# A change to a kernel

A Trainium2 kernel in raw Bass. Each change is traced through the code before it is run; then its result is given, and at the end why.

## The inputs

The reference program's inputs, by name, type and shape:

~~~text
L0_attn_hidden_states: float32 [1, 1024, 256]
L0_attn_q_proj_w: float32 [3072, 256]
L0_attn_kv_a_proj_w: float32 [128, 256]
L0_attn_kv_a_ln_w: float32 [64]
L0_attn_kv_b_proj_w: float32 [4096, 64]
L0_attn_o_proj_w: float32 [256, 2048]
L0_ffn_router_weight: float32 [64, 256]
L0_ffn_gate_up_proj: float32 [64, 256, 192]
L0_ffn_down_proj: float32 [64, 96, 256]
L1_attn_w_f: float32 [256, 256]
L1_attn_w_i: float32 [256, 256]
L1_attn_w_v: float32 [256, 256]
L1_attn_w_q: float32 [256, 256]
L1_attn_w_ro: float32 [256, 256]
L1_attn_w_aux: float32 [256, 256]
L1_attn_w_up: float32 [256, 256]
L1_attn_w_gate: float32 [256, 256]
L1_attn_w_down: float32 [256, 256]
L1_attn_init_state: float32 [256]
L1_ffn_router_w: float32 [256, 8]
L1_ffn_w1: float32 [8, 256, 1024]
L1_ffn_w2: float32 [8, 512, 256]
L1_ffn_w_gate: float32 [256, 1024]
L1_ffn_w_up: float32 [256, 1024]
L1_ffn_w_down: float32 [1024, 256]
~~~

## The kernel

This version passes the check below. Parts that the changes do not touch are left out, as marked.

~~~python
import concourse.bass as bass
from concourse import mybir
from contextlib import ExitStack
P = 128
T, HID = 1024, 256
TILES = T // P
HC = HID // P
HEADS, NOPE, ROPE, VDIM, RANK = 16, 128, 64, 128, 64
QDIM = NOPE + ROPE
PAIRS = HEADS // 2
LN_EPS, RMS_EPS = 1e-5, 1e-6
BANK = 512
MASKED = -1e30
E0, TOP0, CAP, I0 = 64, 8, 128, 96
SLOTS = E0 * CAP
ROW = HID + 2 * TOP0
E1, TOP1, I1, SH = 8, 2, 512, 1024
QUAD = 4
SETS = HEADS // QUAD
GROUPS = TILES * SETS
ROWS_KEPT = 10
SHORT = 64
# ... lines 23 to 29 stand in the diff
          w_mix, router1, w1, w2, sh_gate, sh_up, sh_down, out):
    f32, f32r, bf16, i32, u32 = (mybir.dt.float32, mybir.dt.float32r, mybir.dt.bfloat16,
                                 mybir.dt.int32, mybir.dt.uint32)
    ALU, ACT, AX = mybir.AluOpType, mybir.ActivationFunctionType, mybir.AxisListType
    ctx = ExitStack()
    with ctx:
        def sb(name, shape, dt=f32):
            return ctx.enter_context(nc.sbuf_tensor(name, shape, dt))
        def sem(name):
            return ctx.enter_context(nc.semaphore(name))
        def carve(area):
            at = [0]
# ... lines 42 to 55 left out
        area3 = sb("area3", [P, 8192])
        area4 = sb("area4", [P, 6144])
        cutA2, cutA3, cutB4 = carve(area2), carve(area3), carve(area4)
        cutB3, cutC2, cutC3, cutD3, cutD4 = (carve(a) for a in (area3, area2, area3, area3, area4))
# ... lines 60 to 73 left out
        wkb = cutA3(HEADS, RANK)
# ... lines 75 to 102 left out
        root = sb("root", [P, TILES])
# ... lines 104 to 117 stand in the diff
        top_v = cutB4(TILES, TOP0)
        top_i = sb("top_i", [P, TILES, TOP0], u32)
# ... lines 120 to 135 stand in the diff
        xe = cutB3(RING, ROW)
        xeT = cutB3(2, HC, P)
        sg = cutB3(2, P)[0:I0]
        hT = cutB3(2, P)[0:I0]
# ... lines 140 to 146 stand in the diff
        x2 = cutC3(2, HID)
# ... lines 148 to 154 stand in the diff
        last_rows = area1[:, 0:TILES * TOP1 * HID].rearrange("p (t k n) -> p t k n", t=TILES, k=TOP1)
        sh_g, sh_u, sh_d = cutD4(HC, SH), cutD4(HC, SH), cutD4(SH // P, HID)
        shared = cutD3(TILES, HID)
        x3T = cutD3(HC, T)
# ... lines 159 to 181 left out
        pl1 = sb("pl1", [P, TILES + 1, E1])
# ... lines 183 to 189 left out
        owner_i = sb("owner_i", [P, BLOCKS], i32)
        sl1 = sb("sl1", [P, TILES, TOP1])
        slot1 = sb("slot1", [P, TILES, TOP1], i32)
        weight1 = sb("weight1", [P, TILES, TOP1])
# ... lines 194 to 200 stand in the diff
        misc = ctx.enter_context(nc.psum_tensor("misc_ps", [P, BANK], f32))
        acc = ctx.enter_context(nc.psum_tensor("acc_ps", [P, BANK], f32))
# ... lines 203 to 205 left out
        half = [banks[u][:, b * BANK:(b + 1) * BANK] for u in range(2) for b in range(2)]
        ld_x, ld_xT, ld_kv = (sem(n) for n in ("ld_x", "ld_xT", "ld_kv"))
        ld_head = [sem(f"ld_head{u}") for u in range(2)]
        consts, made = sem("consts"), sem("made")
        x_split, kv_ready, sq_done, keys_done, kT_ps, k_split, lat_split = (
            sem(n) for n in ("x_split", "kv_ready", "sq_done", "keys_done", "kT_ps", "k_split", "lat_split"))
        weff_ps, weff_f32, weff_split, wvo_ps, wvo_done, qT_ps, qT_done = (
            sem(n) for n in ("weff_ps", "weff_f32", "weff_split", "wvo_ps", "wvo_done", "qT_ps", "qT_done"))
        q_half, q_split, scores_ready, max_ready, probs_ready = (
            sem(n) for n in ("q_half", "q_split", "scores_ready", "max_ready", "probs_ready"))
        pT_ps, hi_done, lo_done, ctx_step, ctx_copied, rinv_done, out_ready, out_read = (
# ... lines 217 to 224 stand in the diff
        zeroed, x1T_psd, x1T_done, logits_done, logits_read, chosen_done, place_done, place_read, send_done = (
            sem(n) for n in ("zeroed", "x1T_psd", "x1T_done", "logits_done", "logits_read", "chosen_done",
# ... lines 227 to 237 stand in the diff
         ug_ready, gates_done, mid_step, z_done, r_done, lu_done, mix_ready, mix_read, x3_done) = (
            sem(n) for n in ("ld_wc", "combined", "comb_step", "x2_done", "x2T_psd",
# ... lines 240 to 247 stand in the diff
                             "ch1_done", "pl1_ready", "slots1_ready", "sent1", "tanh1", "consts1", "gs_ready",
                             "gs_silu", "hs_done", "sh_ready", "sh_read", "last_go"))
        ld_w2 = [sem(f"ld_w2_{u}") for u in range(2)]
        ld_xd = [sem(f"ld_xd{u}") for u in range(2)]
        st_yd = [sem(f"st_yd{u}") for u in range(2)]
        (xdT_ps, xdT_half, xdT_done, w1_half, w1_split, w1_used, sgd_done, hd_done, hdT_ps, hdT_done, yd_ps, yd_done,
         final_step, result_done) = (
            sem(n) for n in ("xdT_ps", "xdT_half", "xdT_done", "w1_half", "w1_split", "w1_used", "sgd_done", "hd_done", "hdT_ps", "hdT_done", "yd_ps",
                             "yd_done", "final_step", "result_done"))
        st_out = [sem(f"st_out{u}") for u in range(2)]
        rec_ps = [[half[0], half[1], half[2]], [half[3], pT[0], pT[1]]]
        passed = sem("passed")
# ... lines 260 to 266 stand in the diff
                count[0] += 1
                ins.then_inc(signal, 1)
                eng.wait_ge(signal, base + count[0])
# ... lines 270 to 275 stand in the diff
            with eng.Fori(1, TILES // 2 - 1) as i:
# ... lines 277 to 280 left out
        def before(n, end):
            return not isinstance(n, int) or n < end
# ... lines 283 to 293 left out
        def past(n, first):
            return not isinstance(n, int) or n >= first
        def hold(eng, signal, value):
            eng.wait_ge(signal, value)
            eng.sem_inc(passed, 1)
        def rank2(t):
            return TILES + (t if isinstance(t, int) and t < 2 else 2 * t - 2)
        def rank3(t):
            return TILES + (2 * t + 3 if not isinstance(t, int) or t < TILES - 2 else TILES + t)
        def tile_of(G):
            return G // SETS
# ... lines 305 to 318 left out
        for G in range(GROUPS + 1):
# ... lines 320 to 328 left out
        def seat_of(what, n):
            return (pT + half[0:3])[seats[seat(what, n)]]
# ... lines 331 to 362 left out
        def _(sp):
# ... lines 364 to 416 left out
            sp.wait_ge(x1_done, TILES)
# ... lines 418 to 423 left out
                             w1[e].rearrange("(c p) f -> p c f", p=P)).then_inc(ld_w1, 16)
# ... lines 425 to 452 stand in the diff
                    dst, src = loads_sh[t - TILES + 3]
# ... lines 454 to 456 left out
            def load_block(i, u):
                if past(i, 2):
                    sp.wait_ge(xdT_ps, i - 1)
                sp.dma_start(xd[:, u, :], xd_v[:, bass.ds(i, 1), :]).then_inc(ld_xd[u], 16)
# ... lines 461 to 488 left out
        def _(pool):
            pool.memset(ident[:], 0.0).then_inc(made, 1)
            pool.memset(causal[:], 0.0).then_inc(made, 1)
            pool.memset(minus_half[:], -0.5).then_inc(made, 1)
            pool.wait_ge(made, 3)
            pool.affine_select(out=ident[:], in_=ident[:], compare_op=ALU.not_equal, fill=1.0, base=0,
                               pattern=[[-1, P]], channel_multiplier=1).then_inc(made, 1)
            pool.affine_select(out=causal[:], in_=causal[:], compare_op=ALU.is_ge, fill=MASKED, base=0,
                               pattern=[[-1, P]], channel_multiplier=1).then_inc(made, 1)
# ... lines 498 to 520 stand in the diff
            pool.memset(cb1[:, 0, :], 0.0).then_inc(consts1, 1)
            pool.memset(tally[:], 0.0).then_inc(consts1, 1)
            pool.wait_ge(dve_step, 2)
            pool.tensor_tensor(rms[:], ms[:], minus_half[:], ALU.pow).then_inc(dve_step, 1)
            def split_q(m):
# ... lines 526 to 531 left out
                pool.tensor_tensor(q_los[m % 3], two, q_his[m % 3].bitcast(f32), ALU.subtract).then_inc(q_split, 1)
            def rstd_of(k, s=0):
                pool.wait_ge(var_done, k + 1)
# ... lines 535 to 542 stand in the diff
                    pool.wait_ge(qT_ps, HEADS - 2 + m)
                split_q(m)
            def pool_slot(G, i, n):
                if n % 2 == 0 and n // 2 + 3 < TILES * PAIRS:
                    split_q(n // 2 + 3)
                t, at = divmod(n - 2 * HEADS, HEADS)
# ... lines 549 to 557 left out
            for k in range(TOP0):
                send(TILES - 1, k)
                pool.sem_inc(last_sends, 1)
            def send_home(e, u):
                hold(pool, ye_done, e + 1)
                hold(pool, home_done, e + 2 - u % 2)
                pool.indirect_dma_start(ye_d, bass.IndirectOffsetOnAxis(home_i[:, u:u + 1], 0),
                                        ye[:, u, :], None).then_inc(moved[u], 16)
            pool.wait_ge(zeroed, 16 * ZEROINGS)
            for e in range(RING):
                send_home(e, e)
# ... lines 569 to 597 stand in the diff
                roots(t, t % 2)
# ... lines 599 to 613 left out
        def _(act):
# ... lines 615 to 621 left out
            def q_copy(h, u):
                hold(act, qT_ps, h + 1)
                act.activation(qT[:, bass.ds(h * T, T)], banks[u][:], ACT.Copy,
                               scale=float(QDIM) ** -0.5).then_inc(qT_done, 1)
# ... lines 626 to 634 left out
            def exp_probs(n):
# ... lines 636 to 644 left out
                act.activation(row_of(n)[:, 0:L], score_bank(n)[:, 0:L], ACT.Exp, bias=neg_max[:, n % 4:n % 4 + 1],
                               accum_out=rsum[:, s, k:k + 1]).then_inc(probs_ready, 1)
            def copy_hi(b):
# ... lines 648 to 650 left out
                act.activation(pT_hi[b % 3], seat_of("block", b)[:], ACT.Copy).then_inc(hi_done, 1)
            def copy_ctx(G):
# ... lines 653 to 655 left out
                act.copy(ctxT[:, G % 2, :], ctx_ps[:]).then_inc(ctx_copied, 1)
            def copy_x1T(t):
                act.wait_ge(x1T_psd, t + 1)
# ... lines 659 to 664 stand in the diff
                for place in (2 * i, 2 * i + 1):
                    if route_at(G, place) == "rows":
                        copy_x1T(tile_of(G) - 1)
                    for b in blocks_at(G - 1, place):
                        copy_hi(b)
                if i == QUAD - 1 and 0 <= G - 1 < GROUPS:
# ... lines 671 to 680 stand in the diff
                act.activation(sg[:, b, :], half[b][0:I0, 0:P], ACT.Silu).then_inc(silu_done, 1)
# ... lines 682 to 689 stand in the diff
                expert_out(e, e)
# ... lines 691 to 698 left out
            def copy_x2T(t, u):
                act.wait_ge(x2T_psd, t + 1)
# ... lines 701 to 712 stand in the diff
                (a, b, c), n = rec_ps[u], HC * P
                act.wait_ge(fi_ready, t + 1)
                if past(t, 2):
                    act.wait_ge(lu_done, t - 1)
                act.activation(forget[:, u], of(a[:, 0:n]), ACT.Tanh).then_inc(gates_done, 1)
# ... lines 718 to 725 stand in the diff
                act.activation(lgate[:, u], of(c[:, n:]), ACT.Silu).then_inc(gates_done, 1)
                read_out(t, u)
            def read_out(t, u):
                act.wait_ge(z_done, t + 1)
                if past(t, 2):
# ... lines 731 to 740 stand in the diff
                if n >= 2:
                    act.wait_ge(gs_ready, n - 1)
                for m, w in enumerate((sh_g, sh_u)):
                    act.copy(shw_hi[:, n % 2, m], w[:, :, k * P:(k + 1) * P]).then_inc(shw_half, 1)
# ... lines 745 to 835 left out
        def _(dve):
# ... lines 837 to 904 left out
            def variance(k, src, eps, s=0):
                dve.bn_stats(stats[:], src).then_inc(dve_ln, 1)
                hold(dve, dve_ln, 2 * k + 1)
                dve.bn_aggr(mv[:, s, :], stats[:]).then_inc(dve_ln, 1)
                dve.wait_ge(dve_ln, 2 * k + 2)
                dve.tensor_scalar(mv[:, s, 1:2], mv[:, s, 1:2], eps, None, ALU.add).then_inc(var_done, 1)
            def normalise(k, src, dst, s=0):
                dve.wait_ge(rstd_done, k + 1)
                return dve.tensor_scalar(dst, src, mv[:, s, 0:1], rstd[:, s:s + 1], ALU.subtract, ALU.mult)
            def layernorm(k, src, dst, eps):
                variance(k, src, eps)
                return normalise(k, src, dst)
            def attention_variance(t):
                dve.wait_ge(out_read, (t + 1) * HEADS)
# ... lines 919 to 945 stand in the diff
                else:
# ... lines 947 to 983 stand in the diff
# ... lines 984 to 988 left out
            dve.tensor_tensor(latent[:, :, RANK:], keys[:, :, 0:RANK], latent[:, :, 0:RANK].bitcast(f32),
                              ALU.subtract).then_inc(lat_split, 1)
# ... lines 991 to 993 left out
            def dve_slot(G, i, n):
                t, at = tile_of(G) - 1, (G % SETS, i)
# ... lines 996 to 1004 left out
                if routed:
                    if at == (2, 0):
                        attention_variance(t)
                    if at == (2, 2):
# ... lines 1009 to 1016 stand in the diff
# ... lines 1017 to 1034 left out
            finish_tile(TILES - 1)
# ... lines 1036 to 1052 stand in the diff
                    dve.wait_ge(gu_ready, e - 1)
                dve.tensor_copy(xeT[:, u % 2], pT[u % 2][:, 0:HID].rearrange("p (c n) -> p c n", c=HC)).then_inc(xeT_done, 1)
            def gated(e, u):
# ... lines 1056 to 1058 left out
                dve.tensor_tensor(hT[:, u % 2, :], sg[:, u % 2, :], half[u % 2][0:I0, P:2 * P], ALU.mult).then_inc(h_done, 1)
            def find_mine(e, u):
                dve.wait_ge(ld_xe[u // 2], turn(e, u))
# ... lines 1062 to 1080 stand in the diff
            find_mine(0, 0)
# ... lines 1082 to 1098 left out
            for e in range(E0 - RING, E0):
# ... lines 1100 to 1104 left out
                    find_mine(e + 2, (e + 2) % RING)
# ... lines 1106 to 1132 stand in the diff
                link(dve.scalar_tensor_tensor(value[:, u], igate[:, u], 1.0, value[:, u], ALU.add, ALU.mult))
                for c in range(HC):
                    init = init2[:, c:c + 1] if isinstance(t, int) and t == 0 else state[:, 1 - u, c, P - 1:P]
                    link(dve.tensor_tensor_scan(state[:, u, c, :], forget[:, u, c, :], value[:, u, c, :], init,
                                                ALU.mult, ALU.add))
                q = rec_ps[u][1][:, HC * P:].rearrange("p (c n) -> p c n", c=HC)
                dve.tensor_tensor(zq[:, u], state[:, u], q, ALU.mult).then_inc(z_done, 1)
# ... lines 1140 to 1144 left out
            def add_mix(t, u):
# ... lines 1146 to 1149 left out
                dve.tensor_tensor(y[:], acc[:, 0:HID], x1_flat[:, bass.ds(t * ROW, HID)], ALU.add).then_inc(mix_read, 1)
            def mix_variance(t):
                dve.wait_ge(mix_read, t + 1)
# ... lines 1153 to 1159 stand in the diff
            def step(t, u):
                if before(t, TILES - 1):
                    combine(t + 1, 1 - u)
                if past(t, 1):
# ... lines 1164 to 1170 left out
            def split_weights(n):
                k = n % SC
                dve.wait_ge(shw_half, 2 * n + 2)
                for m, w in enumerate((sh_g, sh_u)):
                    ins = dve.tensor_tensor(shw_lo[:, n % 2, m], w[:, :, k * P:(k + 1) * P],
                                            shw_hi[:, n % 2, m].bitcast(f32), ALU.subtract)
                ins.then_inc(shw_split, 1)
            def split_x3(b):
                for c in range(HC):
                    part = slice(b * BANK, (b + 1) * BANK)
# ... lines 1181 to 1195 left out
            link = chain(dve, d_step)
# ... lines 1197 to 1199 left out
            for t in range(TILES):
                ins = dve.max(tv1[:, t, :], lg1[:, t, :])
            link(ins)
            for t in range(TILES):
                ins = dve.max_index(ti1[:, t, :], tv1[:, t, :], lg1[:, t, :])
# ... lines 1205 to 1214 left out
            for m in range(3):
                onto = tally[:, m + 1, 4:, :] if m < 2 else cb1[:, 1:, :]
# ... lines 1217 to 1223 stand in the diff
            link(dve.tensor_reduce(nblk[:], blk_cmp[:], AX.X, ALU.add))
            link(dve.tensor_tensor_scan(blk_end[:], ones_e[:], nblk[:], 0.0, ALU.mult, ALU.add))
            link(dve.tensor_tensor(blk_start[:], blk_end[:], nblk[:], ALU.subtract))
            link(dve.tensor_scalar(blk_start[:], blk_start[:], float(P), None, ALU.mult))
# ... lines 1228 to 1286 left out
            def block_dve(i, u):
# ... lines 1288 to 1291 left out
                if ahead:
                    dve.sem_inc(passed, 1)
# ... lines 1294 to 1299 left out
                if not before(i, BLOCKS - 2):
# ... lines 1301 to 1307 stand in the diff
                                              (shared if t < TILES // 2 else x1)[:, t, :], ALU.mult, ALU.add))
                dve.scalar_tensor_tensor(result[:, t, :], last_rows[:, t, 1, :], weight1[:, t, 1:2], result[:, t, :],
                                         ALU.mult, ALU.add).then_inc(last_go, 1)
# ... lines 1311 to 1313 left out
            def last_shared(t):
# ... lines 1315 to 1318 left out
                done = 2 * (3 * TILES + t)
# ... lines 1320 to 1360 left out
        def _(pe):
# ... lines 1362 to 1366 left out
            def run_idle(n):
                for _ in range(n):
                    pe.matmul(misc[:, 0:P], ident[:], ident[:], start=True, stop=True)
# ... lines 1370 to 1527 left out
            run_idle(6)
            transpose_x1(TILES - 1)
            route(TILES - 1)
            pe.wait_ge(logits_read, TILES)
# ... lines 1532 to 1542 stand in the diff
                    pe.wait_ge(xeT_done, e - 1)
                for c in range(HC):
                    last = pe.transpose(pT[u % 2][:, c * P:(c + 1) * P], xe[:, u, c * P:(c + 1) * P], ident[:])
                last.then_inc(xeT_ps, 1)
            def gate_up(e, u):
                b = u % 2
                pe.wait_ge(xeT_done, e + 1)
                pe.wait_ge(ld_gu[u // 2], 2 * turn(e, u))
# ... lines 1551 to 1596 left out
            def mix(t, u):
# ... lines 1598 to 1601 left out
                for m, src in enumerate((readout, local)):
                    for c in range(HC):
                        last = pe.matmul(acc[:, 0:HID], src[:, u, c, :], wo_c[:, m, c, :], start=m + c == 0,
                                         stop=m + c == HC)
                last.then_inc(mix_ready, 1)
            pe.wait_ge(ld_wc, 32)
# ... lines 1608 to 1614 stand in the diff
            run_idle(20)
# ... lines 1616 to 1788 left out
~~~

## The check

Each version is built for the chip and then run in the instruction-level simulator with its race detector on. The run must end, and the outputs must be finite and agree with the reference within bounds. A version can fail by a data race, a semaphore race, a deadlock, NaN or inf, wrong values, a read of memory that it has not written, or a refusal by the build. The simulator fills memory that was never written with NaN and refuses most reads of bytes that still belong to an earlier tile.

## Change 1, to the kernel above

~~~diff
--- before.py
+++ after.py
@@ -23,7 +23,8 @@
 LAST_TWO = TILES * HEADS - 2 * QUAD
 BLOCKS = T * TOP1 // P + E1 - 1
 ROWS_ZEROED = SLOTS // T
-ON_DVE = 5
+EARLY = TOP0 // 2
+KEY = T * E0
 IDLE_START = 10
 ZEROINGS = ROWS_ZEROED + -(-BLOCKS * P // (T // 2))
 def build(nc, x, xT, wq, wq_ropeT, wkv_aT, kv_ln, wkv_b, woT, router0T, gate_up0, down0, w_in, init_state,
@@ -104,14 +105,15 @@
         last_eps = sb("last_eps", [P, 1])
         x1_rows = sb("x1_rows", [P, TILES, ROW])
         x1 = x1_rows[:, :, 0:HID]
-        homes, top_f = x1_rows[:, :, HID:HID + TOP0], x1_rows[:, :, HID + TOP0:]
+        top_f, first_home = x1_rows[:, :, HID:HID + TOP0], x1_rows[:, :, HID + TOP0]
+        exps = x1_rows[:, :, HID + TOP0 + 1:]
         zero_rows = area4[:, 6144 - T:]
         cutB4b = carve(area4[:, 1024:])
         router0 = sb("router0", [P, HC, E0])
         earlier = sb("earlier", [P, P], bf16)
         ones_bf = sb("ones_bf", [P, P], bf16)
         iota_e = sb("iota_e", [P, E0])
-        spare = cutB4(TILES, TOP0)
+        by_expert = cutB4(E0)
         x1T = sb("x1T", [P, HC, P])
         logits = cutB4(E0)
         left = cutB4(E0)
@@ -120,16 +122,12 @@
         chosen = sb("chosen", [P, TILES, E0], bf16)
         chosen_before = sb("chosen_before", [P, TILES, E0], bf16)
         place = cutB4(E0)
-        onehot = wkb.rearrange("p h r -> p (h r)")[:, 0:TOP0 * E0].rearrange("p (a b) -> p a b", a=TOP0)
-        placed = wkb.rearrange("p h r -> p (h r)")[:, TOP0 * E0:].rearrange("p (a b) -> p a b", a=TOP0)
-        place8 = cutB4(TILES, TOP0)
-        valid = sb("valid", [P, TILES, TOP0])
-        slot = cutB4(TILES, TOP0)
-        slot_t = sb("slot_t", [P, TOP0])
+        keys8 = sb("keys8", [P, TOP0])
+        keys_i = sb("keys_i", [P, TOP0], i32)
         RING = 8
         send_i = sb("send_i", [P, TILES, TOP0], i32)
         home_i = sb("home_i", [P, RING], i32)
-        weight = sb("weight", [P, TILES, TOP0])
+        hw = sb("hw", [P, 2, RING])
         wsum = sb("wsum", [P, TILES])
         gu_w = cutB4b(RING * HC * 2 * I0).rearrange("p (e c n) -> p e c n", e=RING, c=HC)
         dn_w = cutB4b(RING, HID)[0:I0]
@@ -140,7 +138,6 @@
         ye = cutB3(RING, HID)
         no_home = area3[:, 7168:7168 + E0]
         mine = area3[:, 7168 + E0:7168 + E0 + 4 * TOP0].rearrange("p (a e k) -> p a e k", a=2, e=2)
-        home = area3[:, 7168 + 2 * E0:7168 + 2 * E0 + 2]
         gathered = cutC2(2, TOP0, HID)
         w_c = cutC2(6, HC, HID)
         wo_c = cutC2(2, HC, HID)
@@ -148,7 +145,6 @@
         forget, igate, value, lgate, state, zq, readout, local = (cutC3(2, HC, P) for _ in range(8))
         x2T = cutC3(2, HC, P)
         y_even, y_odd = cutC3(HID), cutC3(HID)
-        y_last = cutC3(2, HID)
         init2 = sb("init2", [P, HC])
         w1_s = area1
         w2_b = area2[:, 0:2 * I1 * HID // P].rearrange("p (u c n) -> p u c n", u=2, c=I1 // P)
@@ -194,7 +190,7 @@
         result = area1[:, TILES * TOP1 * HID:TILES * (TOP1 + 1) * HID].rearrange("p (t n) -> p t n", t=TILES)
         xd_d = nc.dram_tensor("xd_d", (BLOCKS * P, HID), f32).ap()
         yd_d = nc.dram_tensor("yd_d", (BLOCKS * P, HID), f32).ap()
-        xe_d = nc.dram_tensor("xe_d", (SLOTS + T * TOP0, ROW), f32).ap()
+        xe_d = nc.dram_tensor("xe_d", (KEY, ROW), f32).ap()
         ye_d = nc.dram_tensor("ye_d", (SLOTS + T * TOP0, HID), f32).ap()
         banks = [ctx.enter_context(nc.psum_tensor(f"scores{u}", [P, 2 * BANK], f32)) for u in range(2)]
         pT = [ctx.enter_context(nc.psum_tensor(f"probsT_ps{u}", [P, BANK], f32)) for u in range(2)]
@@ -217,8 +213,8 @@
             sem(n) for n in ("pT_ps", "hi_done", "lo_done", "ctx_step", "ctx_copied", "rinv_done", "out_ready",
                              "out_read"))
         dve_w, dve_ln = sem("dve_w"), sem("dve_ln")
-        dve_step, var_done, rstd_done, x1_done, stored = (
-            sem(n) for n in ("dve_step", "var_done", "rstd_done", "x1_done", "stored"))
+        dve_step, var_done, rstd_done, x1_done = (
+            sem(n) for n in ("dve_step", "var_done", "rstd_done", "x1_done"))
         block = ctx.enter_context(nc.Block())
         rows_zeroed, homes_made, home_step, home_done = (
             sem(n) for n in ("rows_zeroed", "homes_made", "home_step", "home_done"))
@@ -227,11 +223,12 @@
                              "place_done", "place_read", "send_done"))
         sent = [sem(f"sent0_{u}") for u in range(2)]
         last_sends = sem("last_sends")
-        consts0, route_step, exp0, weight_done = (
-            sem(n) for n in ("consts0", "route_step", "exp0", "weight_done"))
+        consts0, route_step, exp_ready, exp_done, winv_done = (
+            sem(n) for n in ("consts0", "route_step", "exp_ready", "exp_done", "winv_done"))
         ld_gu = [sem(f"ld_gu{u}") for u in range(RING // 2)]
         ld_xe = [sem(f"ld_xe{u}") for u in range(RING // 2)]
         moved = [sem(f"moved{u}") for u in range(RING)]
+        sent_last = moved[0:TOP0 // 2]
         xeT_ps, xeT_done, gu_ready, silu_done, h_done, ye_ps, ye_done = (
             sem(n) for n in ("xeT_ps", "xeT_done", "gu_ready", "silu_done", "h_done", "ye_ps", "ye_done"))
         (ld_wc, combined, comb_step, x2_done, x2T_psd, x2T_done, fi_ready, vq_ready,
@@ -240,8 +237,8 @@
                              "x2T_done", "fi_ready", "vq_ready", "ug_ready", "gates_done", "mid_step", "z_done",
                              "r_done", "lu_done", "mix_ready", "mix_read", "x3_done"))
         gath = [sem(f"gath{u}") for u in range(2)]
-        gath_last = [sem(f"gath_last{u}") for u in range(2)]
-        last_weighted, last_step, last_summed = (sem(n) for n in ("last_weighted", "last_step", "last_summed"))
+        gath_early = [sem(f"gath_early{u}") for u in range(2)]
+        early_summed = sem("early_summed")
         (ld_w1, ld_sh, ld_router1, x3T_ps, x3T_done, lg1_ready, d_step, ch1_done, pl1_ready, slots1_ready,
          sent1, tanh1, consts1, gs_ready, gs_silu, hs_done, sh_ready, sh_read, last_go) = (
             sem(n) for n in ("ld_w1", "ld_sh", "ld_router1", "x3T_ps", "x3T_done", "lg1_ready", "d_step",
@@ -260,7 +257,6 @@
         root_done = sem("root_done")
         shw_half, shw_split, x3T_half, x3T_split = (sem(n) for n in ("shw_half", "shw_split", "x3T_half", "x3T_split"))
         x1_flat = x1_rows[:].rearrange("p t n -> p (t n)")
-        weight_flat = weight[:].rearrange("p t k -> p (t k)")
         def chain(eng, signal, base=0):
             count = [0]
             def link(ins):
@@ -270,6 +266,8 @@
             return link
         def turn(e, u):
             return 16 // RING * (e - u) + 16
+        def home_turn(e, u):
+            return turn(e, u) + (32 if u < len(sent_last) else 0)
         def steps_two(eng, body):
             body(0, 0)
             body(1, 1)
@@ -425,28 +423,34 @@
             load_w1(0)
             load_w1(1)
             for u in range(2):
-                sp.wait_ge(sent[u], 16 * TILES * TOP0 // 2)
+                sp.wait_ge(sent[u], 16 * (TILES - 1) * TOP0 // 2)
             for e in range(0, RING, 2):
+                sp.wait_ge(sent_last[e // 2], 32)
                 load_rows(e, e)
             with sp.Fori(1, E0 // RING) as i:
                 for u in range(0, RING, 2):
                     load_rows(RING * i + u, u)
                     load_weights(RING * i + u, u)
             homes_v = ye_d[SLOTS:, :].rearrange("(t p k) n -> t p (k n)", p=P, k=TOP0)
-            def load_results(t):
-                rows = homes_v[t].rearrange("p (k n) -> p k n", k=TOP0)
-                sp.dma_start(gathered[:, t % 2, ON_DVE:], rows[:, ON_DVE:]).then_inc(gath_last[t % 2], 16)
-                sp.dma_start(gathered[:, t % 2, 0:ON_DVE], rows[:, 0:ON_DVE]).then_inc(gath[t % 2], 16)
+            def load_results(t, part):
+                k, landed = ((slice(0, EARLY), gath_early), (slice(EARLY, TOP0), gath))[part]
+                sp.dma_start(gathered[:, t % 2, k], homes_v[t].rearrange("p (k n) -> p k n", k=TOP0)[:, k]).then_inc(
+                    landed[t % 2], 16)
             for u in range(RING):
-                sp.wait_ge(moved[u], 16 * E0 // RING)
-            load_results(0)
-            load_results(1)
+                sp.wait_ge(moved[u], home_turn(E0 - RING + u, u) - (16 if u >= EARLY else 0))
+            load_results(0, 0)
+            load_results(1, 0)
+            for u in range(EARLY, RING):
+                sp.wait_ge(moved[u], home_turn(E0 - RING + u, u))
+            load_results(0, 1)
+            load_results(1, 1)
             loads_sh = ((sh_g, sh_gate.rearrange("(c p) f -> p c f", p=P)), (sh_u, sh_up.rearrange("(c p) f -> p c f", p=P)),
                         (sh_d, sh_down.rearrange("(c p) n -> p c n", p=P)))
             for t in range(TILES):
                 sp.wait_ge(combined, t + 1)
                 if t + 2 < TILES:
-                    load_results(t + 2)
+                    load_results(t + 2, 0)
+                    load_results(t + 2, 1)
                 if t + 2 < E1:
                     load_w1(t + 2)
                 if t >= TILES - 3:
@@ -498,23 +502,23 @@
             pool.wait_ge(made, 5)
             pool.tensor_copy(ident_bf[:], ident[:]).then_inc(consts, 1)
             pool.memset(zero_rows[:], 0.0).then_inc(consts0, 1)
-            pool.memset(ones_bf[:], 1.0).then_inc(made, 1)
-            pool.memset(earlier[:], 1.0).then_inc(made, 1)
+            pool.memset(ones_bf[:], float(E0)).then_inc(made, 1)
+            pool.memset(earlier[:], float(E0)).then_inc(made, 1)
             pool.memset(chosen_before[:, 0, :], 0.0).then_inc(made, 1)
             pool.wait_ge(made, 8)
             pool.affine_select(out=earlier[:], in_=earlier[:], compare_op=ALU.is_gt, fill=0.0, base=0,
                                pattern=[[1, P]], channel_multiplier=-1).then_inc(consts0, 1)
             pool.iota(iota_e[:], pattern=[[1, E0]], base=0, channel_multiplier=0,
                       allow_small_or_imprecise_dtypes=True).then_inc(consts0, 1)
-            pool.iota(spare, pattern=[[P, TILES], [T, TOP0]], base=SLOTS, channel_multiplier=1,
-                      allow_small_or_imprecise_dtypes=True).then_inc(consts0, 1)
+            pool.wait_ge(consts0, 3)
+            pool.tensor_scalar(by_expert, iota_e[:], 1.0 - KEY, float(E0 * KEY), ALU.mult, ALU.add).then_inc(consts0, 1)
             pool.iota(iota_b[:], pattern=[[1, BLOCKS]], base=0, channel_multiplier=0,
                       allow_small_or_imprecise_dtypes=True).then_inc(consts1, 1)
             pool.iota(iota_r[:], pattern=[[P, TILES]], base=0, channel_multiplier=0,
                       allow_small_or_imprecise_dtypes=True).then_inc(consts1, 1)
             pool.memset(ones_e[:], 1.0).then_inc(consts1, 1)
             pool.memset(last_eps[:], LN_EPS).then_inc(consts1, 1)
-            pool.iota(homes, pattern=[[P * TOP0, TILES], [1, TOP0]], base=SLOTS, channel_multiplier=TOP0,
+            pool.iota(first_home, pattern=[[P * TOP0, TILES]], base=SLOTS, channel_multiplier=TOP0,
                       allow_small_or_imprecise_dtypes=True).then_inc(homes_made, 1)
             pool.iota(no_home, pattern=[[1, E0]], base=0, channel_multiplier=E0,
                       allow_small_or_imprecise_dtypes=True).then_inc(homes_made, 1)
@@ -535,8 +539,9 @@
                 pool.tensor_tensor(rstd[:, s:s + 1], mv[:, s, 1:2], minus_half[:, 0:1], ALU.pow).then_inc(rstd_done, 1)
             def send(t, k):
                 pool.wait_ge(send_done, t + 1)
-                pool.indirect_dma_start(xe_d, bass.IndirectOffsetOnAxis(send_i[:, t, k:k + 1], 0),
-                                        x1_rows[:, t, :], None).then_inc(sent[k % 2], 16)
+                pool.wait_ge(exp_done, t + 1)
+                pool.indirect_dma_start(xe_d, bass.IndirectOffsetOnAxis(send_i[:, t, k:k + 1], 0), x1_rows[:, t, :],
+                                        None).then_inc(sent[k % 2] if t < TILES - 1 else sent_last[k // 2], 16)
             for m in range(3):
                 pool.wait_ge(qT_done, 2 * m + 2)
                 if m:
@@ -569,29 +574,24 @@
             with pool.Fori(1, E0 // RING) as i:
                 for u in range(RING):
                     send_home(RING * i + u, u)
-            def add_last(t, u):
-                pool.wait_ge(last_weighted, t + 1)
-                if past(t, 2):
-                    pool.wait_ge(comb_step, ON_DVE * (t - 1))
-                for k in range(ON_DVE + 1, TOP0):
-                    onto = gathered[:, u, ON_DVE, :] if k == ON_DVE + 1 else y_last[:, u, :]
-                    if k > ON_DVE + 1:
-                        pool.wait_ge(last_step, (TOP0 - ON_DVE - 2) * t + k - ON_DVE - 1)
-                    ins = pool.tensor_tensor(y_last[:, u, :], onto, gathered[:, u, k, :], ALU.add)
-                    ins.then_inc(last_summed if k == TOP0 - 1 else last_step, 1)
+            def sum_early(t, u):
+                pool.wait_ge(gath_early[u], 8 * (t - u) + 16)
+                half_way = EARLY // 2
+                pool.tensor_tensor(gathered[:, u, half_way:EARLY], gathered[:, u, half_way:EARLY],
+                                   gathered[:, u, 0:half_way], ALU.add).then_inc(early_summed, 1)
             def finish_mix(t):
                 rstd_of(rank3(t), 1)
                 pool.wait_ge(rstd_done, rank3(t) + 1)
                 pool.tensor_scalar(x1[:, t, :], y[:], mv[:, 1, 0:1], rstd[:, 1:2], ALU.subtract,
                                    ALU.mult).then_inc(x3_done, 1)
-            add_last(0, 0)
+            sum_early(0, 0)
+            sum_early(1, 1)
             rstd_of(rank2(0), 0)
-            add_last(1, 1)
             def roots(t, u):
                 if before(t, TILES - 1):
                     rstd_of(rank2(t + 1), 0)
                 if before(t, TILES - 2):
-                    add_last(t + 2, u)
+                    sum_early(t + 2, u)
                 if past(t, 1):
                     finish_mix(t - 1)
             for t in range(TILES):
@@ -659,6 +659,9 @@
                 if t:
                     act.wait_ge(logits_done, t)
                 act.copy(x1T[:], seat_of("rows", t)[:, 0:HID].rearrange("p (c n) -> p c n", c=HC)).then_inc(x1T_done, 1)
+            def exp_choices(t):
+                act.wait_ge(exp_ready, t + 1)
+                act.activation(exps[:, t, :], top_v[:, t, 1:], ACT.Exp, accum_out=wsum[:, t:t + 1]).then_inc(exp_done, 1)
             for n in range(4):
                 exp_probs(n)
             def act_slot(G, i, n):
@@ -671,10 +674,11 @@
                     copy_ctx(G - 1)
                 for m in heads_at(n):
                     exp_probs(m)
+                if SETS + 2 <= G < GROUPS and (G % SETS, i) == (3, 3):
+                    exp_choices(tile_of(G) - 1)
             head_slots(act_slot)
             copy_x1T(TILES - 1)
-            act.wait_ge(exp0, 1)
-            act.activation(weight[:], weight[:], ACT.Exp).then_inc(exp0, 1)
+            exp_choices(TILES - 1)
             def expert_act(e, u):
                 b = u % 2
                 act.wait_ge(gu_ready, e + 1)
@@ -682,8 +686,9 @@
             def expert_out(e, u):
                 act.wait_ge(ye_ps, e + 1)
                 if past(e, RING):
-                    act.wait_ge(moved[u], turn(e, u) - 16)
-                act.copy(ye[:, u, :], half[2 + u % 2][:, 0:HID]).then_inc(ye_done, 1)
+                    act.wait_ge(moved[u], home_turn(e, u) - 16)
+                act.wait_ge(home_done, e + 2 - u % 2)
+                act.activation(ye[:, u, :], half[2 + u % 2][:, 0:HID], ACT.Copy, scale=hw[:, 0, u:u + 1]).then_inc(ye_done, 1)
             expert_act(0, 0)
             for e in range(RING):
                 expert_act(e + 1, (e + 1) % RING)
@@ -701,12 +706,6 @@
                 act.copy(x2T[:, u], x1T_ps_c).then_inc(x2T_done, 1)
                 hold(act, x2_done, t + 1)
                 act.activation(x1_flat[:, bass.ds(t * ROW, HID)], x2[:, u, :], ACT.Copy).then_inc(x2T_done, 1)
-            def weight_last(t, u):
-                hold(act, gath_last[u], 8 * (t - u) + 16)
-                for k in range(ON_DVE, TOP0):
-                    ins = act.activation(gathered[:, u, k, :], gathered[:, u, k, :], ACT.Copy,
-                                         scale=weight_flat[:, bass.ds(t * TOP0 + k, 1)])
-                ins.then_inc(last_weighted, 1)
             def of(ap):
                 return ap.rearrange("p (c n) -> p c n", c=HC)
             def gates(t, u):
@@ -718,8 +717,6 @@
                 act.activation(igate[:, u], of(a[:, n:]), ACT.Tanh, scale=0.5).then_inc(gates_done, 1)
                 act.wait_ge(vq_ready, t + 1)
                 act.activation(value[:, u], of(b[:, 0:n]), ACT.Silu).then_inc(gates_done, 1)
-                if before(t, TILES - 2):
-                    weight_last(t + 2, u)
                 if before(t, TILES - 1):
                     copy_x2T(t + 1, 1 - u)
                 act.wait_ge(ug_ready, t + 1)
@@ -731,10 +728,7 @@
                     act.wait_ge(mix_ready, t - 1)
                 act.activation(readout[:, u], zq[:, u], ACT.Silu, scale=0.5).then_inc(r_done, 1)
             x1T_ps_c = misc[:, 0:HID].rearrange("p (c n) -> p c n", c=HC)
-            act.wait_ge(weight_done, 1)
-            weight_last(0, 0)
             copy_x2T(0, 0)
-            weight_last(1, 1)
             steps_two(act, gates)
             def round_weights(n):
                 k = n % SC
@@ -919,27 +913,28 @@
                 variance(t, x1[:, t, :], LN_EPS)
             def finish_tile(t):
                 normalise(t, x1[:, t, :], x1[:, t, :]).then_inc(x1_done, 1)
-            def read_place(t):
-                dve.wait_ge(place_done, t + 1)
-                dve.tensor_copy(place, seat_of("place", t)[:, 0:E0]).then_inc(place_read, 1)
             def read_logits(t):
                 dve.wait_ge(logits_done, t + 1)
                 dve.tensor_copy(logits, seat_of("logits", t)[:, 0:E0]).then_inc(logits_read, 1)
             def choose(t):
-                done = 13 * t
+                done = 8 * t
                 dve.wait_ge(logits_read, t + 1)
                 dve.max(top_v[:, t, :], logits).then_inc(route_step, 1)
                 yield
                 dve.wait_ge(route_step, done + 1)
                 dve.match_replace(left, top_v[:, t, :], logits, -3e38).then_inc(route_step, 1)
                 yield
+                dve.wait_ge(route_step, done + 2)
+                dve.tensor_tensor(chosen[:, t, :], logits, left, ALU.not_equal).then_inc(chosen_done, 1)
+                yield
                 dve.max_index(top_i[:, t, :], top_v[:, t, :], logits).then_inc(route_step, 1)
                 yield
                 dve.wait_ge(route_step, done + 3)
-                dve.tensor_tensor(chosen[:, t, :], logits, left, ALU.not_equal).then_inc(route_step, 1)
-                dve.tensor_copy(top_f[:, t, :], top_i[:, t, :]).then_inc(chosen_done, 1)
+                dve.tensor_copy(top_f[:, t, :], top_i[:, t, :]).then_inc(route_step, 1)
                 yield
-                dve.wait_ge(route_step, done + 4)
+                dve.tensor_scalar(top_v[:, t, 1:], top_v[:, t, 1:], top_v[:, t, 0:1], None, ALU.subtract).then_inc(exp_ready, 1)
+                yield
+                dve.wait_ge(chosen_done, t + 1)
                 if t + 1 < TILES:
                     dve.tensor_tensor(chosen_before[:, t + 1, :], chosen_before[:, t, :], chosen[:, t, :],
                                       ALU.add).then_inc(route_step, 1)
@@ -947,37 +942,22 @@
                     dve.sem_inc(route_step, 1)
                 yield
             def assign(t):
-                done = 13 * t + 5
-                shape = [P, TOP0, E0]
+                done = 8 * t + 5
                 dve.wait_ge(consts0, 4)
-                dve.wait_ge(chosen_done, t + 1)
-                dve.tensor_tensor(onehot, iota_e[:].unsqueeze(1).broadcast_to(shape),
-                                  top_f[:, t, :].unsqueeze(2).broadcast_to(shape), ALU.is_equal).then_inc(route_step, 1)
+                dve.wait_ge(place_done, t + 1)
+                dve.tensor_tensor(place, seat_of("place", t)[:, 0:E0], by_expert, ALU.add).then_inc(place_read, 1)
                 yield
                 dve.wait_ge(place_read, t + 1)
+                dve.tensor_tensor(place, place, chosen[:, t, :], ALU.mult).then_inc(route_step, 1)
+                yield
                 dve.wait_ge(route_step, done + 1)
-                dve.tensor_tensor(placed, onehot, place.unsqueeze(1).broadcast_to(shape), ALU.mult).then_inc(route_step, 1)
+                dve.max(keys8[:], place).then_inc(route_step, 1)
                 yield
                 dve.wait_ge(route_step, done + 2)
-                dve.tensor_reduce(place8[:, t, :], placed, AX.X, ALU.add).then_inc(route_step, 1)
+                dve.tensor_copy(keys_i[:], keys8[:]).then_inc(route_step, 1)
                 yield
                 dve.wait_ge(route_step, done + 3)
-                dve.tensor_scalar(valid[:, t, :], place8[:, t, :], float(CAP), None, ALU.is_lt)
-                dve.tensor_scalar(slot_t[:], place8[:, t, :], float(CAP - 1), None, ALU.min).then_inc(route_step, 1)
-                yield
-                dve.wait_ge(route_step, done + 4)
-                dve.scalar_tensor_tensor(slot[:, t, :], slot_t[:], float(E0), top_f[:, t, :], ALU.mult,
-                                         ALU.add).then_inc(route_step, 1)
-                yield
-                dve.wait_ge(route_step, done + 5)
-                dve.tensor_tensor(slot_t[:], slot[:, t, :], spare[:, t, :], ALU.subtract).then_inc(route_step, 1)
-                yield
-                dve.wait_ge(route_step, done + 6)
-                dve.tensor_tensor(slot_t[:], slot_t[:], valid[:, t, :], ALU.mult).then_inc(route_step, 1)
-                yield
-                dve.wait_ge(route_step, done + 7)
-                dve.tensor_tensor(send_i[:, t, :], slot_t[:], spare[:, t, :], ALU.add).then_inc(send_done, 1)
-                dve.sem_inc(route_step, 1)
+                dve.tensor_scalar(send_i[:, t, :], keys_i[:], KEY - 1, None, ALU.bitwise_and).then_inc(send_done, 1)
                 yield
             dve.wait_ge(keys_done, TILES + 1)
             dve.wait_ge(qT_ps, HEADS)
@@ -1009,8 +989,6 @@
                         finish_tile(t)
                     if at == (3, 0):
                         read_logits(t)
-                    if at == (3, 2):
-                        read_place(t)
                 go_on()
                 for b in blocks_at(G - 1, 2 * i):
                     copy_lo(b)
@@ -1036,17 +1014,12 @@
             read_logits(TILES - 1)
             for part in choices[TILES - 1]:
                 pass
-            read_place(TILES - 1)
             for part in places[TILES - 1]:
                 pass
-            link = chain(dve, route_step, 13 * TILES)
-            shape = [P, TILES, TOP0]
-            dve.tensor_tensor(weight[:], top_v, top_v[:, :, 0:1].broadcast_to(shape), ALU.subtract).then_inc(exp0, 1)
-            dve.wait_ge(exp0, 2)
-            link(dve.tensor_reduce(wsum[:], weight[:], AX.X, ALU.add))
-            link(dve.reciprocal(wsum[:], wsum[:]))
-            link(dve.tensor_tensor(weight[:], weight[:], wsum[:].unsqueeze(2).broadcast_to(shape), ALU.mult))
-            dve.tensor_tensor(weight[:], weight[:], valid[:], ALU.mult).then_inc(weight_done, 1)
+            dve.wait_ge(exp_done, TILES)
+            dve.tensor_scalar(wsum[:], wsum[:], 1.0, None, ALU.add).then_inc(winv_done, 1)
+            dve.wait_ge(winv_done, 1)
+            dve.reciprocal(wsum[:], wsum[:]).then_inc(winv_done, 1)
             def copy_xeT(e, u):
                 dve.wait_ge(xeT_ps, e + 1)
                 if past(e, 2):
@@ -1062,19 +1035,23 @@
                 if past(e, 2):
                     dve.wait_ge(home_done, e)
                 shape = [P, 2, TOP0]
-                dve.tensor_tensor(mine[:, 0], xe[:, u:u + 2, HID + TOP0:],
-                                  iota_e[:, bass.ds(e, 2)].unsqueeze(2).broadcast_to(shape),
-                                  ALU.is_equal).then_inc(home_step, 2)
-                dve.wait_ge(home_step, 3 * e + 2)
-                dve.tensor_tensor(mine[:, 1], mine[:, 0], xe[:, u:u + 2, HID:HID + TOP0], ALU.mult).then_inc(home_step, 2)
+                for a, test in enumerate((ALU.is_equal, ALU.is_lt)):
+                    dve.tensor_tensor(mine[:, a], xe[:, u:u + 2, HID:HID + TOP0],
+                                      iota_e[:, bass.ds(e, 2)].unsqueeze(2).broadcast_to(shape), test).then_inc(home_step, 2)
+                dve.wait_ge(home_step, 5 * e + 2)
+                dve.tensor_tensor(mine[:, 0, :, 1:], mine[:, 0, :, 1:], xe[:, u:u + 2, HID + TOP0 + 1:],
+                                  ALU.mult).then_inc(home_step, 2)
             def find_home(e, u):
-                dve.wait_ge(home_step, 3 * e + 4)
+                dve.wait_ge(home_step, 5 * e + 6)
                 if past(e, RING):
-                    dve.wait_ge(moved[u], turn(e, u) - 16)
-                    dve.wait_ge(moved[u + 1], turn(e, u) - 16)
-                dve.tensor_reduce(home, mine[:, 1], AX.X, ALU.add).then_inc(home_step, 2)
-                dve.wait_ge(home_step, 3 * e + 6)
-                dve.tensor_tensor(home_i[:, u:u + 2], home, no_home[:, bass.ds(e, 2)], ALU.max).then_inc(home_done, 2)
+                    dve.wait_ge(moved[u], home_turn(e, u) - 16)
+                    dve.wait_ge(moved[u + 1], home_turn(e + 1, u + 1) - 16)
+                dve.tensor_reduce(hw[:, :, u:u + 2], mine, AX.X, ALU.add).then_inc(home_step, 2)
+                dve.wait_ge(home_step, 5 * e + 8)
+                dve.tensor_tensor(hw[:, 1, u:u + 2], hw[:, 1, u:u + 2], xe[:, u:u + 2, HID + TOP0],
+                                  ALU.add).then_inc(home_step, 2)
+                dve.wait_ge(home_step, 5 * e + 10)
+                dve.tensor_tensor(home_i[:, u:u + 2], hw[:, 1, u:u + 2], no_home[:, bass.ds(e, 2)], ALU.max).then_inc(home_done, 2)
             dve.wait_ge(homes_made, 2)
             copy_xeT(0, 0)
             copy_xeT(1, 1)
@@ -1106,27 +1083,21 @@
                 elif e % 2 and e + 1 < E0:
                     find_home(e + 1, (e + 1) % RING)
             def combine(t, u):
+                dve.wait_ge(early_summed, t + 1)
+                dve.wait_ge(gath[u], 8 * (t - u) + 16)
+                dve.tensor_reduce(y_even, gathered[:, u, EARLY // 2:].rearrange("p k n -> p n k"), AX.X,
+                                  ALU.add).then_inc(combined, 1)
+                dve.wait_ge(combined, t + 1)
                 if past(t, 1):
                     dve.wait_ge(x2_done, t)
-                for k in range(ON_DVE):
-                    if k == 0:
-                        dve.wait_ge(gath[u], 8 * (t - u) + 16)
-                    if k == 1:
-                        dve.wait_ge(last_summed, t + 1)
-                    if k >= 2:
-                        dve.wait_ge(comb_step, ON_DVE * t + k - 1)
-                    total = (y_odd, y_even)[k % 2]
-                    onto = (x1_flat[:, bass.ds(t * ROW, HID)], y_last[:, u, :])[k] if k < 2 else total
-                    dve.scalar_tensor_tensor(total, gathered[:, u, k, :], weight_flat[:, bass.ds(t * TOP0 + k, 1)], onto,
-                                             ALU.mult, ALU.add).then_inc(comb_step, 1)
-                dve.wait_ge(comb_step, ON_DVE * (t + 1))
-                dve.tensor_tensor(y_even, y_even, y_odd, ALU.add).then_inc(combined, 1)
-                dve.wait_ge(combined, t + 1)
-                variance(rank2(t), y_even, LN_EPS)
+                dve.scalar_tensor_tensor(y_odd, y_even, wsum[:, bass.ds(t, 1)], x1_flat[:, bass.ds(t * ROW, HID)],
+                                         ALU.mult, ALU.add).then_inc(comb_step, 1)
+                dve.wait_ge(comb_step, t + 1)
+                variance(rank2(t), y_odd, LN_EPS)
             def finish_x2(t, u):
                 if past(t, 2):
                     dve.wait_ge(x2T_done, 2 * t - 2)
-                normalise(rank2(t), y_even, x2[:, u, :]).then_inc(x2_done, 1)
+                normalise(rank2(t), y_odd, x2[:, u, :]).then_inc(x2_done, 1)
             def middle(t, u):
                 link = chain(dve, mid_step, 3 * t)
                 dve.wait_ge(gates_done, 4 * t + 3)
@@ -1153,7 +1124,7 @@
                 variance(rank3(t), y[:], LN_EPS, 1)
             dve.wait_ge(ld_router1, 32)
             dve.tensor_scalar(init2[:], init2[:], 2.0, None, ALU.mult).then_inc(dve_step, 1)
-            dve.wait_ge(weight_done, 1)
+            dve.wait_ge(winv_done, 2)
             dve.wait_ge(dve_step, 4)
             combine(0, 0)
             finish_x2(0, 0)
@@ -1217,7 +1188,8 @@
                 link(dve.tensor_tensor(onto, tally[:, m, 4:, :], tally[:, m, 4 - 2 ** m:4 + TILES - 2 ** m, :], ALU.add))
             dve.sem_inc(ch1_done, 1)
             dve.wait_ge(pl1_ready, 1)
-            link(dve.tensor_copy(pl1[:], acc[:, 0:(TILES + 1) * E1].rearrange("p (t e) -> p t e", e=E1)))
+            link(dve.tensor_scalar(pl1[:], acc[:, 0:(TILES + 1) * E1].rearrange("p (t e) -> p t e", e=E1), 1.0 / E0, None,
+                                   ALU.mult))
             sh5 = [P, E1, TILES]
             link(dve.tensor_tensor(blk_cmp[:], pl1[:, TILES, :].unsqueeze(2).broadcast_to(sh5),
                                    iota_r[:].unsqueeze(1).broadcast_to(sh5), ALU.is_gt))
@@ -1301,7 +1273,7 @@
                     split_weights(SC + i - (BLOCKS - 2))
             def last_sum(t):
                 link = chain(dve, final_step, t)
-                dve.wait_ge(moved[t], 16 * (E0 // RING + TOP1))
+                dve.wait_ge(moved[t], home_turn(E0 - RING + t, t) + 16 * TOP1)
                 if t < TILES // 2:
                     dve.wait_ge(sh_read, t + 1)
                 link(dve.scalar_tensor_tensor(result[:, t, :], last_rows[:, t, 0, :], weight1[:, t, 0:1],
@@ -1532,11 +1504,10 @@
             count_places(TILES - 1)
             run_idle(14)
             pe.wait_ge(send_done, TILES)
-            run_idle(12)
-            for j in range(TOP0):
+            for j in range(2):
                 pe.wait_ge(last_sends, j + 1)
-                run_idle(5)
-            run_idle(10)
+                run_idle(6)
+            run_idle(14)
             def transpose_rows(e, u):
                 pe.wait_ge(ld_xe[u // 2], turn(e, u))
                 if past(e, 2):
@@ -1608,7 +1579,7 @@
             pe.wait_ge(ye_done, E0)
             run_idle(8)
             for u in range(RING - 4, RING):
-                pe.wait_ge(moved[u], 16 * E0 // RING)
+                pe.wait_ge(moved[u], home_turn(E0 - RING + u, u))
                 run_idle(5)
             run_idle(10)
             pe.wait_ge(gath[0], 16)
~~~

### Trace

1. The diff, hunk by hunk.
- Constants: `EARLY` = 4, `KEY` = 65536; `ON_DVE` goes.
- Row layout: `top_f` is columns 256–263, `first_home` is 264, `exps` is 265–271 (7 columns). `by_expert` replaces `spare`; `keys8`, `keys_i`, `hw` are new; `onehot`, `placed`, `place8`, `valid`, `slot`, `weight`, `home`, `y_last` go.
- `xe_d` grows to 65536 rows. `sent_last` aliases `moved[0:4]`, and `home_turn` adds 32 for u < 4.
- SP: per-pair waits on `sent_last`, results loaded in two halves.
- Pool: `earlier` and `ones_bf` hold 64; `sum_early` replaces `add_last`.
- ACT: `exp_choices` is new, the weight is applied in `expert_out`, `weight_last` goes.
- DVE: `choose`, `assign`, `find_mine`, `find_home`, `combine` rewritten, `pl1` scaled by 1/64.
- PE: idle counts and one `moved` wait.

2. Is the key exact? `by_expert` = 64·65536 − 65535e = (64−e)·65536 + e. The place product is 64·count, at most 64·1023 = 65472. The largest sum is about 4.26 million, below 2^24. 64.0 is exact in bf16. Multiplying by `chosen` leaves eight non-zero keys, which `dve.max` sorts by ascending expert. After conversion to int32, `bitwise_and` with 65535 gives 64·count + e, the old slot formula, at most 65535. `xe_d` has 65536 rows. Counts of 128 or more land at or past `SLOTS` = 8192, outside the expert slots. In bounds.

3. Does the step count hold? `choose` adds max, match_replace, max_index, copy, chosen_before: 5. `assign` adds multiply, max, copy: 3. That makes 8, matching `done = 8 * t` and `8 * t + 5`. `chosen` waits for done+2, `top_f` for done+3. The `top_v` subtraction follows the wait covering max_index, which read the old values. Tile 7 starts at 56 and its assign at 61. Consistent.

4. `consts0`: memset 1, affine_select 2, iota 3, then `pool.wait_ge(consts0, 3)` before `by_expert`, which makes 4. `assign` waits for 4. The iota-to-tensor_scalar read is closed by that wait.

5. Weights: column 0 is exp(0) = 1, kept as the equality bit; the seven others are multiplied by `exps`. `mine[:, 0, :, 1:]` and columns 265–271 are both [P,2,7]. `accum_out` sums seven and `wsum + 1.0` completes the denominator, dropped choices included, as before. `combine` applies the reciprocal after the sum, and `dve.wait_ge(winv_done, 2)` guards it.

6. Homes: the rank is the number of chosen experts below e, added to `first_home`, so one token's homes are distinct. An all-zero row gives 8 for e > 0; `no_home` = 64p + e dominates for p ≥ 1 and a result of 8 at p = 0 stays in the scratch part. Homes of dropped choices were read by the old code too, so they needed finite contents there; the zeroing lines are left out and `pool.wait_ge(zeroed, 16 * ZEROINGS)` still precedes the sends home.

7. `home_step`: two tests, a multiply, a reduce, an add, each +2, so 10 per pair, or 5e. Waits of 5e+2, +6, +8, +10 match. `mine` is rewritten only after `home_done` ≥ e. `hw` at e = 8 waits for `moved[0]` ≥ 48: two sends and one send home, after ACT's read of `hw`. `find_home` now reads `xe` column 264 later than the old code read the row; the reload wait in `load_rows` is left out, so that stays open.

8. Can ACT's new wait deadlock? `expert_out(e)` needs `find_home(e)` for its pair. For even e this follows DVE's odd iteration e−1, which needs the silu of e, issued by ACT before `expert_out(e)`. No printed cycle. `hw` is read after `home_done`.

9. Do the pair loads start too early? Rank k ascending means expert ≥ k, so experts 0 and 1 sit in k ≤ 1, which is `sent_last[0]`; experts 2 and 3 in k ≤ 3, and so on, with SP's waits cumulative. Likewise rank k ≤ 3 has expert at most 56+k = 59, so the early half needs the final rounds of u = 0–3 and one round less of u = 4–7. `- (16 if u >= EARLY else 0)` says that. Data order holds.

10. Can a send home meet SP's `sent_last` ≥ 32? u = 0: expert 0 needs load 0, after the wait. u = 1: `expert_out(1)` follows `expert_act(2)`, which needs load 2, after the wait on `moved[1]`. u = 2: `expert_out(2)` follows only `expert_act(3)`; DVE's `find_mine(e + 2)` and PE's row transposes run ahead, in lines partly left out. u = 3: `send_home(3)` must follow the wait before load 6, and the printed lines force load 4 only. Whether PE's lookahead forces load 6 is not shown. The Trainium skill does not order DMA completions on one queue, so this cannot be closed.

11. Totals: `moved[0]` at expert 56 is 128 + 32 = 160 = 2·16 + 8·16. `last_sum` adds 32 to it. `sent[u]` is 16·7·4 for seven tiles. All agree.

12. `combine`: Pool adds slots 0–1 into 2–3, then slots 2–7 are reduced: all eight covered. `early_summed` and `gath` are waited, and the reload waits `combined`. `y_odd` is rewritten after `x2_done` ≥ t. Operands are SBUF fp32, legal on Pool.

13. `exp_choices` at (3,3) needs the sixth choice step after (3,0). The old `read_place` at (3,2) already needed `chosen_done` there, the fourth step of the old `choose`; that the pacing reaches the sixth is likely, but `go_on` is left out. The moved place read precedes `place_read`, which remains the signal that frees the seat.

14. Weighing: the arithmetic, counts and data order close. The riskiest new access is the early read of `xe_d` and of the homes, closed by the sorted ranks with `sp.wait_ge(sent_last[e // 2], 32)`. The shared `moved[2]` and `moved[3]` remain a possible semaphore race depending on unseen lookahead, and the `xe` reload a smaller one. The printed lines favour a pass.

Verdict before the run: it passes the check (chance of passing: 66 in 100).

### Result

The version failed with a semaphore race.

~~~text
SemaphoreRace: Pool (I-1120) increments semaphore 172:moved3 from 32 to 48 and is not ordered after SP (I-177)'s wait for it >= 32, which can be met by Pool (I-1084) (incremented it to 16), Pool (I-1090) (incremented it to 32) and also by Pool (I-1090) (incremented it to 32) and this update: on hardware the wait may pass after either.
~~~

## Trying a fix

Step 10 found this fault at u = 3: SP's wait for moved3 >= 32 is `sp.wait_ge(sent_last[e // 2], 32)` at e = 6, and the raise from 32 to 48 is `send_home(3)`. Pool must first see proof that SP passed all four waits; the landing of load 6 is one.

~~~diff
--- before.py
+++ after.py
@@ -570,4 +570,5 @@
                                         ye[:, u, :], None).then_inc(moved[u], 16)
             pool.wait_ge(zeroed, 16 * ZEROINGS)
+            pool.wait_ge(ld_xe[RING // 2 - 1], 16)
             for e in range(RING):
                 send_home(e, e)
~~~

SP issues load 6 after all four waits, so its landing orders every send home behind them, and the sends that it needs are already issued by Pool, so no cycle appears. The later raise of `ld_xe[3]` for expert 14 is likely ordered after load 6 landed, through its readers, though the waits of `load_rows` are left out. Counts and space stay unchanged. A second fault elsewhere in the large change is the main risk. Chance of passing: 80 in 100.

The patched version passed the check.

The passing run confirms that `pool.wait_ge(ld_xe[RING // 2 - 1], 16)` is enough for the check; the patched version was not run on a chip. The patch cures the fault but adds more order than needed. The first cause's "must first see proof that SP passed all four waits" overstates it. Each raise concerns only the wait on its own semaphore, so `send_home(0, 0)` needs only the wait on `moved[0]`. A raise is also safe when it is ordered after the two sends that the wait counted, so Pool could itself wait for `moved[3]` >= 32 before `send_home(3, 3)`; this too is untried. The patch gives up the overlap of sends home for experts 0 to 2 with load 6. The same line directly before `send_home(3, 3)` would keep more of it, untried; it would not order `send_home(2, 2)` after SP's wait on `moved[2]`, and the printed lines do not show that order either. That the raise for expert 14 is ordered rests on left-out lines, as the forecast says.

## Why change 1 failed

The message gives the rule: a wait on a count must not be reachable by a different set of increments. An increment that the wait did not count is safe when it is ordered after the wait or after the increments that the wait counted. The raise by `send_home(3, 3)` was ordered after neither. Before the change, sends used `sent` and homes used `moved`, so these two groups shared no semaphore.

A chip could be harmed (not run): the Trainium skill's page "DMA: Bandwidth & Descriptors" says two DMAs in flight on one semaphore can fill a count before the earlier has landed, so load 6 could read `xe_d` rows still being written.

The trace in hindsight. Step 10 reached the place, and step 14 let it go with "The printed lines favour a pass". What was assumed is that some lookahead would force load 6. The printed code pointed the other way: expert 3 arrives with load 2, and `expert_out(3, 3)` follows `expert_act(4, 4)`, which needs load 4. Nothing printed in that chain asks for load 6.

Step 10 also took unordered DMA completions as a reason the point could not be closed; on a shared semaphore they are the hazard itself. Step 9's "Data order holds" and step 14's "closed by the sorted ranks" were therefore false for load 6: the ranks are right, but the wait could be met before both of its sends had landed. The other suspicion, `moved[2]`, is not named by the message. The patched version orders that slot too.

The counts in steps 3, 7 and 11 recount correctly, 160 for `moved[0]` at expert 56 included.

To carry over. When a change reuses one semaphore for a second group of DMAs, check for each slot that the first later increment is ordered either after the wait on the earlier total or after the increments that this wait counts. An ordering found for one slot does not carry to the next when waits and increments are indexed differently (`e // 2` against `u`).
